# Reworked prologue: context transpose, K and V projections, weight splitting moved between engines, and new staging buffers for V

A Trainium2 kernel in raw Bass, reviewed for correctness before it was run.

## The reference

~~~python
import numpy as np
import jax
import jax.numpy as jnp
def _softmax(x, axis=-1):
    return jax.nn.softmax(x, axis=axis)
def _gelu(x):
    return jax.nn.gelu(x, approximate=True)
def _silu(x):
    return jax.nn.silu(x)
def _sigmoid(x):
    return jax.nn.sigmoid(x)
def _layernorm(x, axis=-1, eps=1e-05):
    m = jnp.mean(x, axis=axis, keepdims=True)
    v = jnp.var(x, axis=axis, keepdims=True)
    return (x - m) / jnp.sqrt(v + eps)
def _scatter_add(tgt, idx, src, axis=0):
    return tgt.at[idx].add(src)
def _segment_sum(src, seg, n):
    return jax.ops.segment_sum(src, seg, n)
kernel_name = 'mk_xattn_seq_d1_seqx_r2_9019f8'
def setup_inputs(seed: int=0):
    np.random.seed(seed)
    _w = jnp.asarray
    def _rec_inputs():
        import jax
        import jax.numpy as jnp
        _rk = jax.random.key(seed)
        x = -0.0003929 + 0.9999 * jax.random.normal(jax.random.fold_in(_rk, 1), (8, 1024, 1024), jnp.float32)
        _lenS = 1024 - jax.random.randint(jax.random.fold_in(_rk, 7), (8,), 0, max(1, 1024 // 4) + 1, jnp.int32)
        _lenS2 = 64 - jax.random.randint(jax.random.fold_in(_rk, 8), (8,), 0, max(1, 64 // 4) + 1, jnp.int32)
        _ctx_2048P = jax.random.normal(jax.random.fold_in(_rk, 11), (8, 16, 1024), jnp.float32)
        _ctx_2048c = jax.random.dirichlet(jax.random.fold_in(_rk, 511), 0.3 * jnp.ones((16,), jnp.float32), (8, 64))
        _ctx_2048t = jnp.einsum('bsk,bkd->bsd', _ctx_2048c, _ctx_2048P)
        _ctx_2048t = _ctx_2048t * jax.lax.rsqrt(jnp.mean(jnp.square(_ctx_2048t)) + 1e-12) * 0.953939
        ctx_2048 = -8.57375e-05 + 0.999917 * (_ctx_2048t + 0.3 * jax.random.normal(jax.random.fold_in(_rk, 611), (8, 64, 1024), jnp.float32))
        _validS = jnp.arange(1024)[None, :] < _lenS[:, None]
        _validS2 = jnp.arange(64)[None, :] < _lenS2[:, None]
        _causal = jnp.tril(jnp.ones((1024, 1024), dtype=bool))
        mask_BxS2_bf1 = jnp.ones((8, 64), dtype=bool)
        return (x, ctx_2048, mask_BxS2_bf1)
    x, ctx_2048, mask_BxS2_bf1 = _rec_inputs()
    def _L0_xattn_setup():
        import jax, jax.numpy as jnp
        import numpy as np
        HIDDEN = 1024
        HEADS = 16
        HEAD_DIM = HIDDEN // HEADS
        LN_EPS = 1e-05
        GATE_INIT = 0.5
        def _layer_norm(x, gamma, beta):
            mu = jnp.mean(x, axis=-1, keepdims=True)
            var = jnp.mean(jnp.square(x - mu), axis=-1, keepdims=True)
            return (x - mu) * jax.lax.rsqrt(var + LN_EPS) * gamma + beta
        key = jax.random.key(seed)
        ks = jax.random.split(key, 8)
        B, T_TEXT, T_AUDIO = (4, 1024, 750)
        s = 0.02
        return {'hidden_states': jax.random.normal(ks[0], (B, T_TEXT, HIDDEN), jnp.float32), 'audio_kv': jax.random.normal(ks[1], (B, T_AUDIO, HIDDEN), jnp.float32), 'audio_attention_mask': jnp.ones((B, T_AUDIO), dtype=bool), 'Wq': jax.random.normal(ks[2], (HIDDEN, HIDDEN), jnp.float32) * s, 'Wk': jax.random.normal(ks[3], (HIDDEN, HIDDEN), jnp.float32) * s, 'Wv': jax.random.normal(ks[4], (HIDDEN, HIDDEN), jnp.float32) * s, 'Wo': jax.random.normal(ks[5], (HIDDEN, HIDDEN), jnp.float32) * s, 'ln_gamma': jnp.ones((HIDDEN,), jnp.float32), 'ln_beta': jnp.zeros((HIDDEN,), jnp.float32), 'gate': jnp.array([GATE_INIT], jnp.float32)}
    _L0_xattn_all = _L0_xattn_setup()
    _L0_xattn_in = {k: v for k, v in _L0_xattn_all.items() if k in ('Wq', 'Wk', 'Wv', 'Wo', 'ln_gamma', 'ln_beta', 'gate')}
    del _L0_xattn_all
    return {'x': x, 'ctx_2048': ctx_2048, 'mask_BxS2_bf1': mask_BxS2_bf1, 'L0_xattn_Wq': _L0_xattn_in['Wq'], 'L0_xattn_Wk': _L0_xattn_in['Wk'], 'L0_xattn_Wv': _L0_xattn_in['Wv'], 'L0_xattn_Wo': _L0_xattn_in['Wo'], 'L0_xattn_ln_gamma': _L0_xattn_in['ln_gamma'], 'L0_xattn_ln_beta': _L0_xattn_in['ln_beta'], 'L0_xattn_gate': _L0_xattn_in['gate']}
def reference(x, ctx_2048, mask_BxS2_bf1, L0_xattn_Wq, L0_xattn_Wk, L0_xattn_Wv, L0_xattn_Wo, L0_xattn_ln_gamma, L0_xattn_ln_beta, L0_xattn_gate):
    import jax
    import jax.numpy as jnp
    def _L0_xattn_ref(hidden_states, audio_kv, audio_attention_mask, Wq, Wk, Wv, Wo, ln_gamma, ln_beta, gate):
        import jax, jax.numpy as jnp
        import numpy as np
        HIDDEN = 1024
        HEADS = 16
        HEAD_DIM = HIDDEN // HEADS
        LN_EPS = 1e-05
        GATE_INIT = 0.5
        def _layer_norm(x, gamma, beta):
            mu = jnp.mean(x, axis=-1, keepdims=True)
            var = jnp.mean(jnp.square(x - mu), axis=-1, keepdims=True)
            return (x - mu) * jax.lax.rsqrt(var + LN_EPS) * gamma + beta
        B, Tt, D = hidden_states.shape
        Ta = audio_kv.shape[1]
        scale = HEAD_DIM ** (-0.5)
        a = _layer_norm(audio_kv, ln_gamma, ln_beta)
        Q = (hidden_states @ Wq.T).reshape(B, Tt, HEADS, HEAD_DIM).transpose(0, 2, 1, 3)
        K = (a @ Wk.T).reshape(B, Ta, HEADS, HEAD_DIM).transpose(0, 2, 1, 3)
        V = (a @ Wv.T).reshape(B, Ta, HEADS, HEAD_DIM).transpose(0, 2, 1, 3)
        scores = jnp.einsum('bhtd,bhsd->bhts', Q, K) * scale
        mask = audio_attention_mask[:, None, None, :]
        scores = jnp.where(mask, scores, jnp.float32(-jnp.inf))
        attn = jax.nn.softmax(scores, axis=-1)
        out = jnp.einsum('bhts,bhsd->bhtd', attn, V)
        out = out.transpose(0, 2, 1, 3).reshape(B, Tt, D)
        out = out @ Wo.T
        return hidden_states + jnp.tanh(gate) * out
    x = _L0_xattn_ref(x, ctx_2048, mask_BxS2_bf1, L0_xattn_Wq, L0_xattn_Wk, L0_xattn_Wv, L0_xattn_Wo, L0_xattn_ln_gamma, L0_xattn_ln_beta, L0_xattn_gate)
    return x
_drawn_inputs = setup_inputs
def setup_inputs(seed=0):
    import zlib
    import numpy as np
    out = dict(_drawn_inputs(seed))
    spreads = {'L0_xattn_ln_gamma': (1.0, 0.6), 'L0_xattn_ln_beta': (0.0, 0.428)}
    factors = {'L0_xattn_Wq': 3.727, 'L0_xattn_Wk': 3.745}
    for name, (base, spread) in spreads.items():
        noise = np.random.default_rng([zlib.crc32(name.encode()), seed]).standard_normal(out[name].shape)
        drawn = base * np.exp(spread * noise) if base else spread * noise
        out[name] = jnp.asarray(drawn.astype(out[name].dtype))
    for name, factor in factors.items():
        out[name] = (out[name] * factor).astype(out[name].dtype)
    return out
~~~

## The kernel before

This version passed the check below.

~~~python
from contextlib import ExitStack
import concourse.bass as bass
from concourse import mybir
ALU = mybir.AluOpType
ACT = mybir.ActivationFunctionType
AX = mybir.AxisListType
F32 = mybir.dt.float32
F32R = mybir.dt.float32r
U8 = mybir.dt.uint8
P = 128
EPS = 1e-5
HEAD = 64
def xattn_kernel(nc, x, x_t, ctx_x, mask, wq_t, wk_t, wv_t, wo_t, gamma, beta, gate, out):
    rows, D = x.shape
    B, S = mask.shape
    T = rows // B
    TB = 512
    NBLK = T // TB
    NC = D // P
    UNITS = NBLK * NC
    TILES = T // P
    TPB = TB // P
    CT = B * S // P
    G = NC // 2
    GROUPS = TPB * 2
    WSLOTS = 4
    SCORES_LAG, TRANSPOSE_LAG, VALUES_LAG, STORE_LAG = 1, 2, 3, 4
    assert NBLK == 2 and NC == 8 and CT == 4 and B * S == TB
    k_scr = nc.dram_tensor("k_scratch", [P, NC, B * S], F32, kind="Internal").ap()
    vhi_scr = nc.dram_tensor("v_hi_scratch", [B * S, D], F32, kind="Internal").ap()
    vlo_scr = nc.dram_tensor("v_lo_scratch", [B * S, D], F32, kind="Internal").ap()
    ot_scr = nc.dram_tensor("o_t_scratch", [B * D, T], F32, kind="Internal").ap()
    with ExitStack() as ctx:
        def sb(name, shape, dt=F32):
            return ctx.enter_context(nc.sbuf_tensor(name, shape, dt))
        def sem(name):
            return ctx.enter_context(nc.semaphore(name))
        def sems(name, n):
            return [sem(f"{name}{i}") for i in range(n)]
        banks = ctx.enter_context(nc.psum_tensor("banks", [P, 8, 512], F32))
        w_hi = sb("w_hi", [P, NC, D], F32R)
        w_lo = sb("w_lo", [P, NC, D], F32R)
        act_in = sb("act_in", [P, NC, TB])
        act_hi = sb("act_hi", [P, 2, NC, TB], F32R)
        act_lo = sb("act_lo", [P, 2, NC, TB], F32R)
        w_stage = sb("w_stage", [P, WSLOTS, D])
        k_diag = sb("k_diag", [P, NC, P])
        v_diag_hi = sb("v_diag_hi", [P, NC, P], F32R)
        v_diag_lo = sb("v_diag_lo", [P, NC, P], F32R)
        q_t = sb("q_t", [P, 2, TB])
        probs = sb("probs", [P, 4, TB])
        p_hi = sb("p_hi", [P, 2, TB], F32R)
        p_lo = sb("p_lo", [P, 2, TB], F32R)
        o_t = sb("o_t", [P, 2, TB])
        ident = sb("ident", [P, P])
        mask_u8 = sb("mask_u8", [P, B, S], U8)
        mask_bias = sb("mask_bias", [P, B, S])
        gamma_s = sb("gamma_s", [P, NC])
        beta_s = sb("beta_s", [P, NC])
        gate_s = sb("gate_s", [P, 1])
        tanh_gate = sb("tanh_gate", [P, 1])
        neg_half = sb("neg_half", [P, 1])
        stats = sb("stats", [P, CT, 2, 6])
        mean_var = sb("mean_var", [P, CT, 2])
        var_eps = sb("var_eps", [P, CT])
        rstd = sb("rstd", [P, CT])
        neg_max = sb("neg_max", [P, 2, GROUPS])
        row_sum = sb("row_sum", [P, 2, GROUPS])
        row_rec = sb("row_rec", [P, 2, GROUPS])
        ctx_n = act_in[:].rearrange("p c t -> p (c t)").rearrange("p (i d) -> p i d", i=CT)
        a_hi, a_lo = act_hi[:, 1], act_lo[:, 1]
        ring_hi = act_hi[:, 0].rearrange("p c t -> p (c t)").rearrange("p (s d) -> p s d", s=WSLOTS)
        ring_lo = act_lo[:, 0].rearrange("p c t -> p (c t)").rearrange("p (s d) -> p s d", s=WSLOTS)
        out_hi = p_hi
        out_lo = p_lo
        res = [probs[:, 0:2, :], probs[:, 2:4, :], q_t[:, :, :], o_t[:, :, :]]
        consts_in = sem("consts_in")
        ident_zero = sem("ident_zero")
        ident_made = sem("ident_made")
        diag_zeroed = sem("diag_zeroed")
        mask_step = sem("mask_step")
        gate_ready = sem("gate_ready")
        ctx_in = sems("ctx_in", CT)
        stats_made = sem("stats_made")
        mean_made = sem("mean_made")
        var_added = sem("var_added")
        rstd_made = sem("rstd_made")
        normed = sem("normed")
        a_transposed = sem("a_transposed")
        a_scaled = sem("a_scaled")
        a_hi_made = sem("a_hi_made")
        a_lo_made = sem("a_lo_made")
        w_in = sems("w_in", WSLOTS)
        w_hi_made = sem("w_hi_made")
        w_lo_made = sem("w_lo_made")
        w_used = sem("w_used")
        k_copied = sem("k_copied")
        k_stored = sems("k_stored", 4)
        v_hi_copied = sem("v_hi_copied")
        v_lo_copied = sem("v_lo_copied")
        v_stored = sems("v_stored", 2)
        k_in = sems("k_in", G)
        v_in = sems("v_in", G)
        act_loaded = sems("act_loaded", NC)
        act_hi_made = sem("act_hi_made")
        act_lo_made = sem("act_lo_made")
        q_done = sem("q_done")
        q_copied = sem("q_copied")
        scores_done = sem("scores_done")
        masked = sem("masked")
        max_done = sem("max_done")
        shifted = sem("shifted")
        exp_done = sem("exp_done")
        sum_done = sem("sum_done")
        rec_done = sem("rec_done")
        probs_done = sem("probs_done")
        p_transposed = sem("p_transposed")
        p_hi_made = sem("p_hi_made")
        p_lo_made = sem("p_lo_made")
        o_done = sem("o_done")
        o_copied = sem("o_copied")
        o_stored = sems("o_stored", 2)
        res_in = sems("res_in", 4)
        out_done = sem("out_done")
        out_added = sem("out_added")
        out_stored = sems("out_stored", 4)
        def wait(eng, s, value):
            if not isinstance(value, int) or value > 0:
                eng.wait_ge(s, value)
        def steps(b, lags):
            for j in range(UNITS):
                for stage, lag in lags:
                    ju = j - lag
                    if ju >= 0:
                        stage(b, ju)
                    elif not isinstance(b, int) or b > 0:
                        stage(b - 1, ju + UNITS)
        def last_steps(lags):
            for j in range(max(lag for _, lag in lags)):
                for stage, lag in lags:
                    if j < lag:
                        stage(B - 1, j - lag + UNITS)
        def all_batches(eng, lags):
            steps(0, lags)
            with eng.Fori(1, B - 1) as b:
                steps(b, lags)
            steps(B - 1, lags)
            last_steps(lags)
        def weight_chunk(w):
            c = w % NC
            return (wk_t, wv_t, wq_t, wo_t)[w // NC][c * P:(c + 1) * P, :]
        def split_target(w):
            if w < 2 * NC:
                return ring_hi[:, w % WSLOTS, :], ring_lo[:, w % WSLOTS, :]
            return w_hi[:, w % NC, :], w_lo[:, w % NC, :]
        block = ctx.enter_context(nc.Block())
        @block.sync
        def _(sp):
            def load_weight(w):
                wait(sp, w_lo_made, w - WSLOTS + 1)
                sp.dma_start(w_stage[:, w % WSLOTS, :], weight_chunk(w)).then_inc(w_in[w % WSLOTS], 16)
            def load_act(b, blk, c, src):
                sp.dma_start(act_in[:, c, :], src[bass.ds(b * D + c * P, P), blk * TB:(blk + 1) * TB]
                             ).then_inc(act_loaded[c], 16)
            def load_k(b, q):
                for h in range(2):
                    r = slice(h * HEAD, (h + 1) * HEAD)
                    sp.dma_start(k_diag[r, 2 * q:2 * q + 2, r],
                                 k_scr[r, 2 * q:2 * q + 2, bass.ds(b * S, S)]).then_inc(k_in[q], 16)
            def load_v(b, q):
                for h in range(2):
                    r = slice(h * HEAD, (h + 1) * HEAD)
                    for diag, scr in ((v_diag_hi, vhi_scr), (v_diag_lo, vlo_scr)):
                        src = scr[bass.ds(b * S, S), 2 * q * P:(2 * q + 2) * P].rearrange(
                            "s (g e) -> s g e", g=2)[:, :, r]
                        sp.dma_start(diag[r, 2 * q:2 * q + 2, r].bitcast(F32), src).then_inc(v_in[q], 16)
            for i in range(CT):
                sp.dma_start(ctx_n[:, i, :], ctx_x[i * P:(i + 1) * P, :]).then_inc(ctx_in[i], 16)
            sp.dma_start(gamma_s[:], gamma).then_inc(consts_in, 16)
            sp.dma_start(beta_s[:], beta).then_inc(consts_in, 16)
            sp.dma_start(gate_s[:], gate.partition_broadcast(P)).then_inc(consts_in, 16)
            sp.dma_start(mask_u8[:], mask.partition_broadcast(P)).then_inc(consts_in, 16)
            for w in range(12):
                load_weight(w)
            for p in range(NC):
                sp.wait_ge(k_copied, p + 1)
                sp.dma_start(k_scr[:, p, :], probs[:, p % 4, :]).then_inc(k_stored[p % 4], 16)
            for w in range(12, 16):
                load_weight(w)
            sp.wait_ge(a_transposed, NC)
            for c in range(NC):
                load_act(0, 0, c, x_t)
            for w in range(16, 24):
                load_weight(w)
            for s in k_stored:
                sp.wait_ge(s, 32)
            sp.wait_ge(diag_zeroed, 3)
            for q in range(G):
                load_k(0, q)
            for i in range(2 * CT):
                sp.wait_ge(v_lo_copied, i + 1)
                r, cols = slice(i // 2 * P, (i // 2 + 1) * P), slice(i % 2 * 512, (i % 2 + 1) * 512)
                sp.dma_start(vhi_scr[r, cols], out_hi[:, i % 2, :].bitcast(F32)).then_inc(v_stored[i % 2], 16)
                sp.dma_start(vlo_scr[r, cols], out_lo[:, i % 2, :].bitcast(F32)).then_inc(v_stored[i % 2], 16)
            for s in v_stored:
                sp.wait_ge(s, 32 * CT)
            for q in range(G):
                load_v(0, q)
            for c in range(NC):
                sp.wait_ge(act_lo_made, c + 1)
                load_act(0, 1, c, x_t)
            for w in range(24, 24 + WSLOTS):
                load_weight(w)
            def store_o(b, j):
                u = b * UNITS + j
                sp.wait_ge(o_copied, u + 1)
                sp.dma_start(ot_scr[bass.ds(b * D + j % NC * P, P), j // NC * TB:(j // NC + 1) * TB],
                             o_t[:, j % 2, :]).then_inc(o_stored[j % 2], 16)
            def load_next_kv(b, j):
                if j < NC or j % 2 == 0 or (isinstance(b, int) and b == B - 1):
                    return
                sp.wait_ge(o_done, b * UNITS + j + 1)
                load_k(b + 1, (j - NC) // 2)
                load_v(b + 1, (j - NC) // 2)
            def load_block_after_next(b, j):
                blk, c = j // NC, j % NC
                sp.wait_ge(act_lo_made, (b * NBLK + blk + 1) * NC + c + 1)
                if isinstance(b, int) and b == B - 1:
                    sp.wait_ge(o_stored[c % 2], 16 * ((blk * NC + c) // 2 + 1))
                    load_act(0, blk, c, ot_scr)
                else:
                    load_act(b + 1, blk, c, x_t)
            all_batches(sp, [(load_block_after_next, 0), (store_o, STORE_LAG), (load_next_kv, STORE_LAG)])
            for w in range(24 + WSLOTS, 32):
                load_weight(w)
            for s in o_stored:
                sp.wait_ge(s, 16 * B * UNITS // 2)
            def load_res(b, j):
                v = b * TILES + j
                if isinstance(b, int) and b == 0 and j < 4:
                    sp.wait_ge(p_transposed, B * UNITS)
                else:
                    sp.wait_ge(out_stored[j % 4], 16 * (b * (TILES // 4) + j // 4))
                sp.dma_start(res[j % 4], x[bass.ds(v * P, P), :].rearrange("p (a n) -> p a n", a=2)
                             ).then_inc(res_in[j % 4], 16)
            def load_out_block(b, j):
                blk = j // TPB
                if isinstance(b, int) and b == B - 1:
                    return
                for c in (2 * (j % TPB), 2 * (j % TPB) + 1):
                    sp.wait_ge(act_lo_made, ((B + b) * NBLK + blk + 1) * NC + c + 1)
                    load_act(b + 1, blk, c, ot_scr)
            def store_out(b, j):
                v = b * TILES + j
                sp.wait_ge(out_added, v + 1)
                sp.dma_start(out[bass.ds(v * P, P), :].rearrange("p (a n) -> p a n", a=2), res[j % 4]
                             ).then_inc(out_stored[j % 4], 16)
            def out_batch(b):
                last = isinstance(b, int) and b == B - 1
                for j in range(TILES):
                    if j + 2 < TILES:
                        load_res(b, j + 2)
                    elif not last:
                        load_res(b + 1, j + 2 - TILES)
                    load_out_block(b, j)
                    store_out(b, j)
            load_res(0, 0)
            load_res(0, 1)
            out_batch(0)
            with sp.Fori(1, B - 1) as b:
                out_batch(b)
            out_batch(B - 1)
            for s in out_stored:
                sp.wait_ge(s, 16 * B * TILES // 4)
        @block.gpsimd
        def _(pool):
            nc.gpsimd.memset(ident[:], 0.0).then_inc(ident_zero, 1)
            pool.wait_ge(ident_zero, 1)
            nc.gpsimd.affine_select(out=ident[:], in_=ident[:], compare_op=ALU.not_equal, fill=1.0, base=0,
                                    pattern=[[-1, P]], channel_multiplier=1).then_inc(ident_made, 1)
            nc.gpsimd.memset(neg_half[:], -0.5).then_inc(ident_zero, 1)
            nc.gpsimd.memset(k_diag[:], 0.0).then_inc(diag_zeroed, 1)
            nc.gpsimd.memset(v_diag_hi[:].bitcast(F32), 0.0).then_inc(diag_zeroed, 1)
            nc.gpsimd.memset(v_diag_lo[:].bitcast(F32), 0.0).then_inc(diag_zeroed, 1)
            pool.wait_ge(ident_zero, 2)
            for i in range(CT):
                pool.wait_ge(var_added, i + 1)
                nc.gpsimd.tensor_tensor(rstd[:, i:i + 1], var_eps[:, i:i + 1], neg_half[:], ALU.pow
                                        ).then_inc(rstd_made, 1)
            def split_lo(n, par, c):
                pool.wait_ge(act_hi_made, n * NC + c + 1)
                nc.gpsimd.tensor_tensor(act_lo[:, par, c, :], act_in[:, c, :], act_hi[:, par, c, :].bitcast(F32),
                                        ALU.subtract).then_inc(act_lo_made, 1)
            for c in range(NC):
                split_lo(0, 0, c)
            def normalise(b, j):
                u = b * UNITS + j
                pr = probs[:, j % 4, :].rearrange("p (g s) -> p g s", s=S)
                rec = row_rec[:, j % 2, :].unsqueeze(2).to_broadcast([P, GROUPS, S])
                pool.wait_ge(rec_done, u + 1)
                nc.gpsimd.tensor_tensor(pr, pr, rec, ALU.mult).then_inc(probs_done, 1)
            def split_next(b, j):
                split_lo(b * NBLK + j // NC + 1, (j // NC + 1) % 2, j % NC)
            all_batches(pool, [(split_next, 0), (normalise, TRANSPOSE_LAG)])
            def out_batch(b):
                for j in range(TILES):
                    blk = j // TPB
                    if isinstance(b, int) and b == B - 1 and blk == 1:
                        continue
                    for c in (2 * (j % TPB), 2 * (j % TPB) + 1):
                        split_lo((B + b) * NBLK + blk + 1, (blk + 1) % 2, c)
            with pool.Fori(0, B - 1) as b:
                out_batch(b)
            out_batch(B - 1)
        @block.scalar
        def _(act):
            def split_weight_hi(w):
                act.wait_ge(w_in[w % WSLOTS], 16 * (w // WSLOTS + 1))
                if w < 2 * NC:
                    wait(act, w_used, w - WSLOTS + 1)
                nc.scalar.copy(split_target(w)[0], w_stage[:, w % WSLOTS, :]).then_inc(w_hi_made, 1)
            def split_hi(n, par, c):
                nc.scalar.copy(act_hi[:, par, c, :], act_in[:, c, :]).then_inc(act_hi_made, 1)
            act.wait_ge(consts_in, 64)
            nc.scalar.activation(tanh_gate[:], gate_s[:], ACT.Tanh).then_inc(gate_ready, 1)
            for w in range(WSLOTS):
                split_weight_hi(w)
            for c in range(NC):
                act.wait_ge(a_scaled, c + 1)
                nc.scalar.copy(a_hi[:, c, :], q_t[:, c % 2, :]).then_inc(a_hi_made, 1)
            for w in range(WSLOTS, NC):
                split_weight_hi(w)
            split_weight_hi(NC)
            split_weight_hi(NC + 1)
            for p in range(NC):
                act.wait_ge(w_used, NC)
                if p >= 4:
                    act.wait_ge(k_stored[p % 4], 16)
                nc.scalar.mul(probs[:, p % 4, :], banks[:, p, :], HEAD ** -0.5).then_inc(k_copied, 1)
            for w in range(NC + 2, 24):
                split_weight_hi(w)
            for c in range(NC):
                act.wait_ge(act_loaded[c], 16)
                act.wait_ge(w_used, 13 + c // 2)
                split_hi(0, 0, c)
            for i in range(2 * CT):
                act.wait_ge(w_used, 2 * NC)
                if i >= 2:
                    act.wait_ge(v_stored[i % 2], 32 * (i // 2))
                nc.scalar.copy(out_hi[:, i % 2, :], banks[:, i, :]).then_inc(v_hi_copied, 1)
            def copy_q(b, j):
                u = b * UNITS + j
                act.wait_ge(q_done, u + 1)
                wait(act, scores_done, u - 1)
                nc.scalar.copy(q_t[:, j % 2, :], banks[:, j % 2, :]).then_inc(q_copied, 1)
            def split_next(b, j):
                n = b * NBLK + j // NC
                act.wait_ge(act_loaded[j % NC], 16 * (n + 2))
                if j % NC == 0:
                    if isinstance(b, int) and b == 0 and j == 0:
                        act.wait_ge(w_used, 2 * NC)
                    else:
                        act.wait_ge(q_done, n * NC)
                split_hi(n + 1, (j // NC + 1) % 2, j % NC)
            def exponential(b, j):
                u = b * UNITS + j
                act.wait_ge(shifted, u + 1)
                nc.scalar.activation(probs[:, j % 4, :], probs[:, j % 4, :], ACT.Exp).then_inc(exp_done, 1)
            def split_p_hi(b, j):
                u = b * UNITS + j
                act.wait_ge(p_transposed, u + 1)
                wait(act, o_done, u - 1)
                if isinstance(b, int) and b == 0 and j < 2:
                    act.wait_ge(v_stored[j], 32 * CT)
                nc.scalar.copy(p_hi[:, j % 2, :], banks[:, 4 + j % 2, :]).then_inc(p_hi_made, 1)
            def copy_o(b, j):
                u = b * UNITS + j
                act.wait_ge(o_done, u + 1)
                wait(act, o_stored[j % 2], b * (16 * UNITS // 2) + 16 * (j // 2))
                nc.scalar.copy(o_t[:, j % 2, :], banks[:, 6 + j % 2, :]).then_inc(o_copied, 1)
            all_batches(act, [(copy_q, 1), (split_p_hi, VALUES_LAG), (split_next, 0),
                              (copy_o, STORE_LAG), (exponential, SCORES_LAG)])
            act.wait_ge(q_done, B * UNITS)
            for w in range(24, 32):
                split_weight_hi(w)
            def out_batch(b):
                for j in range(TILES):
                    blk = j // TPB
                    if isinstance(b, int) and b == B - 1 and blk == 1:
                        continue
                    n = (B + b) * NBLK + blk
                    for c in (2 * (j % TPB), 2 * (j % TPB) + 1):
                        act.wait_ge(act_loaded[c], 16 * (n + 2))
                        if c == 0:
                            if isinstance(b, int) and b == 0 and j == 0:
                                act.wait_ge(q_done, B * UNITS)
                            else:
                                act.wait_ge(out_done, (b * NBLK + blk) * TPB)
                        split_hi(n + 1, (blk + 1) % 2, c)
            out_batch(0)
            with act.Fori(1, B - 1) as b:
                out_batch(b)
            out_batch(B - 1)
        @block.vector
        def _(dve):
            dve.wait_ge(consts_in, 64)
            bias_flat, mask_flat = mask_bias[:], mask_u8[:]
            nc.vector.tensor_scalar(bias_flat, mask_flat, -1.0, 3e38, ALU.add, ALU.mult).then_inc(mask_step, 1)
            dve.wait_ge(mask_step, 1)
            nc.vector.tensor_scalar(bias_flat, bias_flat, 3e38, None, ALU.mult).then_inc(mask_step, 1)
            for i in range(CT):
                dve.wait_ge(ctx_in[i], 16)
                for h in range(2):
                    nc.vector.bn_stats(stats[:, i, h, :], ctx_n[:, i, h * 512:(h + 1) * 512]).then_inc(stats_made, 1)
                dve.wait_ge(stats_made, 2 * i + 2)
                nc.vector.bn_aggr(mean_var[:, i, :], stats[:, i, :, :]).then_inc(mean_made, 1)
                dve.wait_ge(mean_made, i + 1)
                nc.vector.tensor_scalar(var_eps[:, i:i + 1], mean_var[:, i, 1:2], EPS, None, ALU.add
                                        ).then_inc(var_added, 1)
            for i in range(CT):
                dve.wait_ge(rstd_made, i + 1)
                nc.vector.tensor_scalar(ctx_n[:, i, :], ctx_n[:, i, :], mean_var[:, i, 0:1], rstd[:, i:i + 1],
                                        ALU.subtract, ALU.mult).then_inc(normed, 1)
            def split_weight_lo(w):
                hi, lo = split_target(w)
                dve.wait_ge(w_hi_made, w + 1)
                nc.vector.tensor_tensor(lo, w_stage[:, w % WSLOTS, :], hi.bitcast(F32), ALU.subtract
                                        ).then_inc(w_lo_made, 1)
            for w in range(WSLOTS):
                split_weight_lo(w)
            for c in range(NC):
                dve.wait_ge(a_transposed, c + 1)
                if c >= 2:
                    dve.wait_ge(a_lo_made, c - 1)
                nc.vector.tensor_scalar(q_t[:, c % 2, :], banks[:, c, :], gamma_s[:, c:c + 1], beta_s[:, c:c + 1],
                                        ALU.mult, ALU.add).then_inc(a_scaled, 1)
                dve.wait_ge(a_hi_made, c + 1)
                nc.vector.tensor_tensor(a_lo[:, c, :], q_t[:, c % 2, :], a_hi[:, c, :].bitcast(F32), ALU.subtract
                                        ).then_inc(a_lo_made, 1)
            for w in range(WSLOTS, 24):
                split_weight_lo(w)
            for i in range(2 * CT):
                dve.wait_ge(v_hi_copied, i + 1)
                nc.vector.tensor_tensor(out_lo[:, i % 2, :], banks[:, i, :], out_hi[:, i % 2, :].bitcast(F32),
                                        ALU.subtract).then_inc(v_lo_copied, 1)
            def split_p_lo(b, j):
                u = b * UNITS + j
                dve.wait_ge(p_hi_made, u + 1)
                nc.vector.tensor_tensor(p_lo[:, j % 2, :], banks[:, 4 + j % 2, :], p_hi[:, j % 2, :].bitcast(F32),
                                        ALU.subtract).then_inc(p_lo_made, 1)
            def grouped(j):
                return probs[:, j % 4, :].rearrange("p (g s) -> p g s", s=S)
            def sum_rows(b, j):
                u = b * UNITS + j
                dve.wait_ge(exp_done, u + 1)
                nc.vector.reduce_sum(row_sum[:, j % 2, :], grouped(j), AX.X).then_inc(sum_done, 1)
            def invert_sums(b, j):
                u = b * UNITS + j
                dve.wait_ge(sum_done, u + 1)
                wait(dve, probs_done, u - 1)
                nc.vector.reciprocal(row_rec[:, j % 2, :], row_sum[:, j % 2, :]).then_inc(rec_done, 1)
            def mask_scores(b, j):
                u = b * UNITS + j
                dve.wait_ge(scores_done, u + 1)
                wait(dve, p_transposed, u - 3)
                if isinstance(b, int) and b == 0 and j < 4:
                    dve.wait_ge(k_stored[j], 32)
                bias = mask_bias[:, bass.ds(b, 1), :].to_broadcast([P, GROUPS, S])
                scores = banks[:, 2 + j % 2, :].rearrange("p (g s) -> p g s", s=S)
                nc.vector.tensor_tensor(grouped(j), scores, bias, ALU.add).then_inc(masked, 1)
            def row_max(b, j):
                u = b * UNITS + j
                dve.wait_ge(masked, u + 1)
                nc.vector.tensor_reduce(neg_max[:, j % 2, :], grouped(j), AX.X, ALU.max, negate=True
                                        ).then_inc(max_done, 1)
            def shift(b, j):
                u = b * UNITS + j
                dve.wait_ge(max_done, u + 1)
                top = neg_max[:, j % 2, :].unsqueeze(2).to_broadcast([P, GROUPS, S])
                nc.vector.tensor_tensor(grouped(j), grouped(j), top, ALU.add).then_inc(shifted, 1)
            all_batches(dve, [(sum_rows, TRANSPOSE_LAG), (split_p_lo, VALUES_LAG), (invert_sums, TRANSPOSE_LAG),
                              (mask_scores, SCORES_LAG), (row_max, SCORES_LAG), (shift, SCORES_LAG)])
            for w in range(24, 32):
                split_weight_lo(w)
            def out_batch(b):
                for j in range(TILES):
                    v = b * TILES + j
                    if isinstance(b, int) and b == 0 and j == 0:
                        dve.wait_ge(gate_ready, 1)
                    dve.wait_ge(out_done, v + 1)
                    dve.wait_ge(res_in[j % 4], 16 * (b * (TILES // 4) + j // 4 + 1))
                    k = 2 * (j % 4)
                    nc.vector.scalar_tensor_tensor(out=res[j % 4], in0=banks[:, k:k + 2, :], scalar=tanh_gate[:, 0:1],
                                                   in1=res[j % 4], op0=ALU.mult, op1=ALU.add).then_inc(out_added, 1)
            out_batch(0)
            with dve.Fori(1, B - 1) as b:
                out_batch(b)
            out_batch(B - 1)
        @block.tensor
        def _(pe):
            def product(to, w_parts, m_parts, first, last):
                (wh, wl), (mh, ml) = w_parts, m_parts
                pe.matmul(to, wl, mh, start=first, stop=False)
                pe.matmul(to, wh, ml, start=False, stop=False)
                return pe.matmul(to, wh, mh, start=False, stop=last)
            pe.wait_ge(ident_made, 1)
            for i in range(CT):
                pe.wait_ge(normed, i + 1)
                for c in range(NC):
                    t = pe.transpose(banks[:, c, i * P:(i + 1) * P], ctx_n[:, i, c * P:(c + 1) * P], ident[:])
                    if i == CT - 1:
                        t.then_inc(a_transposed, 1)
            for c in range(NC):
                pe.wait_ge(w_lo_made, c + 1)
                pe.wait_ge(a_lo_made, c + 1)
                if c == 0:
                    pe.wait_ge(a_scaled, NC)
                for p in range(NC):
                    cols = slice(p * P, (p + 1) * P)
                    m = product(banks[:, p, :],
                                (ring_hi[:, c % WSLOTS, cols], ring_lo[:, c % WSLOTS, cols]),
                                (a_hi[:, c, :], a_lo[:, c, :]), c == 0, c == NC - 1)
                m.then_inc(w_used, 1)
            for c in range(NC):
                w = NC + c
                pe.wait_ge(w_lo_made, w + 1)
                for i in range(2 * CT):
                    if c == 0:
                        pe.wait_ge(k_copied, i + 1)
                    rows_, cols = slice(i // 2 * P, (i // 2 + 1) * P), slice(i % 2 * 512, (i % 2 + 1) * 512)
                    m = product(banks[:, i, :], (a_hi[:, c, rows_], a_lo[:, c, rows_]),
                                (ring_hi[:, w % WSLOTS, cols], ring_lo[:, w % WSLOTS, cols]), c == 0, c == NC - 1)
                m.then_inc(w_used, 1)
            def q_part(b, j, chunks):
                u, blk, p = b * UNITS + j, j // NC, j % NC
                n = b * NBLK + blk
                if 0 in chunks:
                    wait(pe, q_copied, u - 1)
                    if isinstance(b, int) and b == 0 and j < 2:
                        pe.wait_ge(v_lo_copied, j + 1)
                    if isinstance(b, int) and b == 0 and j == 0:
                        pe.wait_ge(w_lo_made, 3 * NC)
                for c in chunks:
                    if p == 0:
                        pe.wait_ge(act_lo_made, n * NC + c + 1)
                    cols = slice(p * P, (p + 1) * P)
                    m = product(banks[:, j % 2, :], (w_hi[:, c, cols], w_lo[:, c, cols]),
                                (act_hi[:, blk, c, :], act_lo[:, blk, c, :]), c == 0, c == NC - 1)
                if NC - 1 in chunks:
                    m.then_inc(q_done, 1)
            def q_first(b, j):
                q_part(b, j, range(0, NC // 2))
            def q_second(b, j):
                q_part(b, j, range(NC // 2, NC))
            def scores(b, j):
                u, p = b * UNITS + j, j % NC
                pe.wait_ge(q_copied, u + 1)
                wait(pe, masked, u - 1)
                if isinstance(b, int) and b == 0 and j < 2:
                    pe.wait_ge(v_lo_copied, 3 + j)
                if j < NC and p % 2 == 0:
                    pe.wait_ge(k_in[p // 2], 32 * b + 32)
                for t in range(TPB):
                    cols = slice(t * P, (t + 1) * P)
                    m = pe.matmul(banks[:, 2 + j % 2, cols], q_t[:, j % 2, cols], k_diag[:, p, :],
                                  start=True, stop=True)
                m.then_inc(scores_done, 1)
            def transpose_p(b, j):
                u = b * UNITS + j
                pe.wait_ge(probs_done, u + 1)
                wait(pe, p_lo_made, u - 1)
                if isinstance(b, int) and b == 0 and j < 2:
                    pe.wait_ge(v_lo_copied, 5 + j)
                for t in range(TPB):
                    cols = slice(t * P, (t + 1) * P)
                    m = pe.transpose(banks[:, 4 + j % 2, cols], probs[:, j % 4, cols], ident[:])
                m.then_inc(p_transposed, 1)
            def values(b, j):
                u, p = b * UNITS + j, j % NC
                pe.wait_ge(p_lo_made, u + 1)
                wait(pe, o_copied, u - 1)
                if isinstance(b, int) and b == 0 and j < 2:
                    pe.wait_ge(v_lo_copied, 7 + j)
                if j < NC and p % 2 == 0:
                    pe.wait_ge(v_in[p // 2], 64 * b + 64)
                product(banks[:, 6 + j % 2, :], (v_diag_hi[:, p, :], v_diag_lo[:, p, :]),
                        (p_hi[:, j % 2, :], p_lo[:, j % 2, :]), True, True).then_inc(o_done, 1)
            all_batches(pe, [(q_first, 0), (scores, SCORES_LAG), (values, VALUES_LAG), (q_second, 0),
                             (transpose_p, TRANSPOSE_LAG)])
            def out_batch(b):
                for j in range(TILES):
                    v, blk, t = b * TILES + j, j // TPB, j % TPB
                    n = (B + b) * NBLK + blk
                    first = isinstance(b, int) and b == 0 and j == 0
                    wait(pe, out_added, v - 3)
                    if first:
                        pe.wait_ge(o_copied, B * UNITS)
                    for c in range(NC):
                        if t == 0:
                            pe.wait_ge(act_lo_made, n * NC + c + 1)
                        if first:
                            pe.wait_ge(w_lo_made, 3 * NC + c + 1)
                        rows_ = slice(t * P, (t + 1) * P)
                        for h in range(2):
                            cols = slice(h * 512, (h + 1) * 512)
                            m = product(banks[:, 2 * (j % 4) + h, :],
                                        (act_hi[:, blk, c, rows_], act_lo[:, blk, c, rows_]),
                                        (w_hi[:, c, cols], w_lo[:, c, cols]), c == 0, c == NC - 1)
                    m.then_inc(out_done, 1)
            out_batch(0)
            with pe.Fori(1, B - 1) as b:
                out_batch(b)
            out_batch(B - 1)
def kernel(x, ctx_2048, mask_BxS2_bf1, L0_xattn_Wq, L0_xattn_Wk, L0_xattn_Wv, L0_xattn_Wo,
           L0_xattn_ln_gamma, L0_xattn_ln_beta, L0_xattn_gate):
    import numpy as np
    import concourse.bacc as bacc
    from concourse.bass_utils import run_bass_kernel_spmd
    x = np.asarray(x)
    b, t, d = x.shape
    def laid(a):
        return np.ascontiguousarray(a)
    arrays = {
        "x": laid(x.reshape(b * t, d)),
        "x_t": laid(x.transpose(0, 2, 1).reshape(b * d, t)),
        "ctx_x": laid(np.asarray(ctx_2048).reshape(-1, d)),
        "mask": laid(np.asarray(mask_BxS2_bf1)),
        "wq_t": laid(np.asarray(L0_xattn_Wq).T),
        "wk_t": laid(np.asarray(L0_xattn_Wk).T),
        "wv_t": laid(np.asarray(L0_xattn_Wv).T),
        "wo_t": laid(np.asarray(L0_xattn_Wo).T),
        "gamma": laid(np.asarray(L0_xattn_ln_gamma).reshape(-1, P).T),
        "beta": laid(np.asarray(L0_xattn_ln_beta).reshape(-1, P).T),
        "gate": laid(np.asarray(L0_xattn_gate)),
    }
    nc = bacc.Bacc("TRN2", target_bir_lowering=False, num_devices=1)
    args = [nc.dram_tensor(name, a.shape, mybir.dt.from_np(a.dtype), kind="ExternalInput").ap()
            for name, a in arrays.items()]
    out = nc.dram_tensor("out", (b * t, d), F32, kind="ExternalOutput").ap()
    xattn_kernel(nc, *args, out)
    r = run_bass_kernel_spmd(nc, [arrays], core_ids=[0])
    return r.results[0]["out"].reshape(b, t, d)
~~~

## The change

The change shortens the phase before the attention loop. Wk goes straight into `w_hi`/`w_lo`, GpSimd takes over the low halves of Wk and Wv, and the K projection runs in two halves of four PSUM banks. Context transposes rotate through banks 4 to 7, so the first K half can accumulate in banks 0 to 3 while later chunks are still being transposed and scaled. V is evacuated through eight separate hi and lo buffers taken from idle SBUF, so no V copy waits for a V store to drain.

~~~diff
--- before.py
+++ after.py
@@ -70,10 +70,12 @@
         ctx_n = act_in[:].rearrange("p c t -> p (c t)").rearrange("p (i d) -> p i d", i=CT)
         a_hi, a_lo = act_hi[:, 1], act_lo[:, 1]
         ring_hi = act_hi[:, 0].rearrange("p c t -> p (c t)").rearrange("p (s d) -> p s d", s=WSLOTS)
         ring_lo = act_lo[:, 0].rearrange("p c t -> p (c t)").rearrange("p (s d) -> p s d", s=WSLOTS)
-        out_hi = p_hi
-        out_lo = p_lo
+        stage_slots = w_stage[:].rearrange("p s (h t) -> p (s h) t", h=2)
+        v_out_hi = [stage_slots[:, i, :] for i in range(2 * CT)]
+        v_out_lo = [probs[:, i, :] for i in range(4)] + [o_t[:, i, :] for i in range(2)] + \
+                   [p_hi[:, i, :].bitcast(F32) for i in range(2)]
         res = [probs[:, 0:2, :], probs[:, 2:4, :], q_t[:, :, :], o_t[:, :, :]]
         consts_in = sem("consts_in")
         ident_zero = sem("ident_zero")
         ident_made = sem("ident_made")
@@ -91,15 +93,17 @@
         a_hi_made = sem("a_hi_made")
         a_lo_made = sem("a_lo_made")
         w_in = sems("w_in", WSLOTS)
         w_hi_made = sem("w_hi_made")
-        w_lo_made = sem("w_lo_made")
-        w_used = sem("w_used")
+        kv_lo_made = sem("kv_lo_made")
+        qo_lo_made = sem("qo_lo_made")
+        k_done = sem("k_done")
+        wv_used = sem("wv_used")
         k_copied = sem("k_copied")
         k_stored = sems("k_stored", 4)
         v_hi_copied = sem("v_hi_copied")
         v_lo_copied = sem("v_lo_copied")
-        v_stored = sems("v_stored", 2)
+        v_stored = sem("v_stored")
         k_in = sems("k_in", G)
         v_in = sems("v_in", G)
         act_loaded = sems("act_loaded", NC)
         act_hi_made = sem("act_hi_made")
@@ -149,16 +153,19 @@
         def weight_chunk(w):
             c = w % NC
             return (wk_t, wv_t, wq_t, wo_t)[w // NC][c * P:(c + 1) * P, :]
         def split_target(w):
-            if w < 2 * NC:
+            if NC <= w < 2 * NC:
                 return ring_hi[:, w % WSLOTS, :], ring_lo[:, w % WSLOTS, :]
             return w_hi[:, w % NC, :], w_lo[:, w % NC, :]
         block = ctx.enter_context(nc.Block())
         @block.sync
         def _(sp):
             def load_weight(w):
-                wait(sp, w_lo_made, w - WSLOTS + 1)
+                if w - WSLOTS >= 2 * NC:
+                    sp.wait_ge(qo_lo_made, w - WSLOTS - 2 * NC + 1)
+                else:
+                    wait(sp, kv_lo_made, w - WSLOTS + 1)
                 sp.dma_start(w_stage[:, w % WSLOTS, :], weight_chunk(w)).then_inc(w_in[w % WSLOTS], 16)
             def load_act(b, blk, c, src):
                 sp.dma_start(act_in[:, c, :], src[bass.ds(b * D + c * P, P), blk * TB:(blk + 1) * TB]
                              ).then_inc(act_loaded[c], 16)
@@ -179,19 +186,17 @@
             sp.dma_start(gamma_s[:], gamma).then_inc(consts_in, 16)
             sp.dma_start(beta_s[:], beta).then_inc(consts_in, 16)
             sp.dma_start(gate_s[:], gate.partition_broadcast(P)).then_inc(consts_in, 16)
             sp.dma_start(mask_u8[:], mask.partition_broadcast(P)).then_inc(consts_in, 16)
-            for w in range(12):
+            for w in range(13):
                 load_weight(w)
             for p in range(NC):
                 sp.wait_ge(k_copied, p + 1)
                 sp.dma_start(k_scr[:, p, :], probs[:, p % 4, :]).then_inc(k_stored[p % 4], 16)
-            for w in range(12, 16):
-                load_weight(w)
             sp.wait_ge(a_transposed, NC)
             for c in range(NC):
                 load_act(0, 0, c, x_t)
-            for w in range(16, 24):
+            for w in range(13, 24):
                 load_weight(w)
             for s in k_stored:
                 sp.wait_ge(s, 32)
             sp.wait_ge(diag_zeroed, 3)
@@ -199,12 +204,11 @@
                 load_k(0, q)
             for i in range(2 * CT):
                 sp.wait_ge(v_lo_copied, i + 1)
                 r, cols = slice(i // 2 * P, (i // 2 + 1) * P), slice(i % 2 * 512, (i % 2 + 1) * 512)
-                sp.dma_start(vhi_scr[r, cols], out_hi[:, i % 2, :].bitcast(F32)).then_inc(v_stored[i % 2], 16)
-                sp.dma_start(vlo_scr[r, cols], out_lo[:, i % 2, :].bitcast(F32)).then_inc(v_stored[i % 2], 16)
-            for s in v_stored:
-                sp.wait_ge(s, 32 * CT)
+                sp.dma_start(vhi_scr[r, cols], v_out_hi[i]).then_inc(v_stored, 16)
+                sp.dma_start(vlo_scr[r, cols], v_out_lo[i]).then_inc(v_stored, 16)
+            sp.wait_ge(v_stored, 64 * CT)
             for q in range(G):
                 load_v(0, q)
             for c in range(NC):
                 sp.wait_ge(act_lo_made, c + 1)
@@ -278,16 +282,22 @@
             pool.wait_ge(ident_zero, 1)
             nc.gpsimd.affine_select(out=ident[:], in_=ident[:], compare_op=ALU.not_equal, fill=1.0, base=0,
                                     pattern=[[-1, P]], channel_multiplier=1).then_inc(ident_made, 1)
             nc.gpsimd.memset(neg_half[:], -0.5).then_inc(ident_zero, 1)
-            nc.gpsimd.memset(k_diag[:], 0.0).then_inc(diag_zeroed, 1)
-            nc.gpsimd.memset(v_diag_hi[:].bitcast(F32), 0.0).then_inc(diag_zeroed, 1)
-            nc.gpsimd.memset(v_diag_lo[:].bitcast(F32), 0.0).then_inc(diag_zeroed, 1)
             pool.wait_ge(ident_zero, 2)
             for i in range(CT):
                 pool.wait_ge(var_added, i + 1)
                 nc.gpsimd.tensor_tensor(rstd[:, i:i + 1], var_eps[:, i:i + 1], neg_half[:], ALU.pow
                                         ).then_inc(rstd_made, 1)
+            for w in range(2 * NC):
+                if w == NC:
+                    nc.gpsimd.memset(k_diag[:], 0.0).then_inc(diag_zeroed, 1)
+                    nc.gpsimd.memset(v_diag_hi[:].bitcast(F32), 0.0).then_inc(diag_zeroed, 1)
+                    nc.gpsimd.memset(v_diag_lo[:].bitcast(F32), 0.0).then_inc(diag_zeroed, 1)
+                hi, lo = split_target(w)
+                pool.wait_ge(w_hi_made, w + 1)
+                nc.gpsimd.tensor_tensor(lo, w_stage[:, w % WSLOTS, :], hi.bitcast(F32), ALU.subtract
+                                        ).then_inc(kv_lo_made, 1)
             def split_lo(n, par, c):
                 pool.wait_ge(act_hi_made, n * NC + c + 1)
                 nc.gpsimd.tensor_tensor(act_lo[:, par, c, :], act_in[:, c, :], act_hi[:, par, c, :].bitcast(F32),
                                         ALU.subtract).then_inc(act_lo_made, 1)
@@ -315,10 +325,12 @@
         @block.scalar
         def _(act):
             def split_weight_hi(w):
                 act.wait_ge(w_in[w % WSLOTS], 16 * (w // WSLOTS + 1))
-                if w < 2 * NC:
-                    wait(act, w_used, w - WSLOTS + 1)
+                if NC + WSLOTS <= w < 2 * NC:
+                    act.wait_ge(wv_used, w - NC - WSLOTS + 1)
+                elif w == 2 * NC:
+                    act.wait_ge(k_done, 2)
                 nc.scalar.copy(split_target(w)[0], w_stage[:, w % WSLOTS, :]).then_inc(w_hi_made, 1)
             def split_hi(n, par, c):
                 nc.scalar.copy(act_hi[:, par, c, :], act_in[:, c, :]).then_inc(act_hi_made, 1)
             act.wait_ge(consts_in, 64)
@@ -327,28 +339,30 @@
                 split_weight_hi(w)
             for c in range(NC):
                 act.wait_ge(a_scaled, c + 1)
                 nc.scalar.copy(a_hi[:, c, :], q_t[:, c % 2, :]).then_inc(a_hi_made, 1)
-            for w in range(WSLOTS, NC):
+                if c < NC - WSLOTS:
+                    split_weight_hi(WSLOTS + c)
+            def copy_k(half):
+                act.wait_ge(k_done, half + 1)
+                for p in range(4 * half, 4 * half + 4):
+                    if p >= 4:
+                        act.wait_ge(k_stored[p % 4], 16)
+                    nc.scalar.mul(probs[:, p % 4, :], banks[:, p, :], HEAD ** -0.5).then_inc(k_copied, 1)
+            copy_k(0)
+            for w in range(NC, NC + WSLOTS):
                 split_weight_hi(w)
-            split_weight_hi(NC)
-            split_weight_hi(NC + 1)
-            for p in range(NC):
-                act.wait_ge(w_used, NC)
-                if p >= 4:
-                    act.wait_ge(k_stored[p % 4], 16)
-                nc.scalar.mul(probs[:, p % 4, :], banks[:, p, :], HEAD ** -0.5).then_inc(k_copied, 1)
-            for w in range(NC + 2, 24):
+            copy_k(1)
+            for w in range(NC + WSLOTS, 3 * NC):
                 split_weight_hi(w)
             for c in range(NC):
                 act.wait_ge(act_loaded[c], 16)
-                act.wait_ge(w_used, 13 + c // 2)
+                act.wait_ge(wv_used, 5 + c // 2)
                 split_hi(0, 0, c)
+            act.wait_ge(wv_used, NC)
+            act.wait_ge(qo_lo_made, NC)
             for i in range(2 * CT):
-                act.wait_ge(w_used, 2 * NC)
-                if i >= 2:
-                    act.wait_ge(v_stored[i % 2], 32 * (i // 2))
-                nc.scalar.copy(out_hi[:, i % 2, :], banks[:, i, :]).then_inc(v_hi_copied, 1)
+                nc.scalar.copy(v_out_hi[i].bitcast(F32R), banks[:, i, :]).then_inc(v_hi_copied, 1)
             def copy_q(b, j):
                 u = b * UNITS + j
                 act.wait_ge(q_done, u + 1)
                 wait(act, scores_done, u - 1)
@@ -357,9 +371,9 @@
                 n = b * NBLK + j // NC
                 act.wait_ge(act_loaded[j % NC], 16 * (n + 2))
                 if j % NC == 0:
                     if isinstance(b, int) and b == 0 and j == 0:
-                        act.wait_ge(w_used, 2 * NC)
+                        act.wait_ge(wv_used, NC)
                     else:
                         act.wait_ge(q_done, n * NC)
                 split_hi(n + 1, (j // NC + 1) % 2, j % NC)
             def exponential(b, j):
@@ -369,10 +383,10 @@
             def split_p_hi(b, j):
                 u = b * UNITS + j
                 act.wait_ge(p_transposed, u + 1)
                 wait(act, o_done, u - 1)
-                if isinstance(b, int) and b == 0 and j < 2:
-                    act.wait_ge(v_stored[j], 32 * CT)
+                if isinstance(b, int) and b == 0 and j == 0:
+                    act.wait_ge(v_stored, 64 * CT)
                 nc.scalar.copy(p_hi[:, j % 2, :], banks[:, 4 + j % 2, :]).then_inc(p_hi_made, 1)
             def copy_o(b, j):
                 u = b * UNITS + j
                 act.wait_ge(o_done, u + 1)
@@ -424,11 +438,9 @@
             def split_weight_lo(w):
                 hi, lo = split_target(w)
                 dve.wait_ge(w_hi_made, w + 1)
                 nc.vector.tensor_tensor(lo, w_stage[:, w % WSLOTS, :], hi.bitcast(F32), ALU.subtract
-                                        ).then_inc(w_lo_made, 1)
-            for w in range(WSLOTS):
-                split_weight_lo(w)
+                                        ).then_inc(qo_lo_made, 1)
             for c in range(NC):
                 dve.wait_ge(a_transposed, c + 1)
                 if c >= 2:
                     dve.wait_ge(a_lo_made, c - 1)
@@ -436,13 +448,15 @@
                                         ALU.mult, ALU.add).then_inc(a_scaled, 1)
                 dve.wait_ge(a_hi_made, c + 1)
                 nc.vector.tensor_tensor(a_lo[:, c, :], q_t[:, c % 2, :], a_hi[:, c, :].bitcast(F32), ALU.subtract
                                         ).then_inc(a_lo_made, 1)
-            for w in range(WSLOTS, 24):
+            for w in range(2 * NC, 3 * NC):
                 split_weight_lo(w)
+            for s in k_stored:
+                dve.wait_ge(s, 32)
             for i in range(2 * CT):
                 dve.wait_ge(v_hi_copied, i + 1)
-                nc.vector.tensor_tensor(out_lo[:, i % 2, :], banks[:, i, :], out_hi[:, i % 2, :].bitcast(F32),
+                nc.vector.tensor_tensor(v_out_lo[i].bitcast(F32R), banks[:, i, :], v_out_hi[i],
                                         ALU.subtract).then_inc(v_lo_copied, 1)
             def split_p_lo(b, j):
                 u = b * UNITS + j
                 dve.wait_ge(p_hi_made, u + 1)
@@ -462,10 +476,10 @@
             def mask_scores(b, j):
                 u = b * UNITS + j
                 dve.wait_ge(scores_done, u + 1)
                 wait(dve, p_transposed, u - 3)
-                if isinstance(b, int) and b == 0 and j < 4:
-                    dve.wait_ge(k_stored[j], 32)
+                if isinstance(b, int) and b == 0 and j == 0:
+                    dve.wait_ge(v_stored, 64 * CT)
                 bias = mask_bias[:, bass.ds(b, 1), :].to_broadcast([P, GROUPS, S])
                 scores = banks[:, 2 + j % 2, :].rearrange("p (g s) -> p g s", s=S)
                 nc.vector.tensor_tensor(grouped(j), scores, bias, ALU.add).then_inc(masked, 1)
             def row_max(b, j):
@@ -503,44 +517,53 @@
                 pe.matmul(to, wl, mh, start=first, stop=False)
                 pe.matmul(to, wh, ml, start=False, stop=False)
                 return pe.matmul(to, wh, mh, start=False, stop=last)
             pe.wait_ge(ident_made, 1)
-            for i in range(CT):
-                pe.wait_ge(normed, i + 1)
-                for c in range(NC):
-                    t = pe.transpose(banks[:, c, i * P:(i + 1) * P], ctx_n[:, i, c * P:(c + 1) * P], ident[:])
-                    if i == CT - 1:
-                        t.then_inc(a_transposed, 1)
-            for c in range(NC):
-                pe.wait_ge(w_lo_made, c + 1)
-                pe.wait_ge(a_lo_made, c + 1)
-                if c == 0:
-                    pe.wait_ge(a_scaled, NC)
-                for p in range(NC):
+            def transpose_context(c):
+                if c >= 4:
+                    pe.wait_ge(a_scaled, c - 3)
+                for i in range(CT):
+                    if c == 0:
+                        pe.wait_ge(normed, i + 1)
+                    t = pe.transpose(banks[:, 4 + c % 4, i * P:(i + 1) * P], ctx_n[:, i, c * P:(c + 1) * P], ident[:])
+                t.then_inc(a_transposed, 1)
+            def k_chunk(half, c):
+                if half == 0:
+                    pe.wait_ge(kv_lo_made, c + 1)
+                    pe.wait_ge(a_lo_made, c + 1)
+                for p in range(4 * half, 4 * half + 4):
                     cols = slice(p * P, (p + 1) * P)
-                    m = product(banks[:, p, :],
-                                (ring_hi[:, c % WSLOTS, cols], ring_lo[:, c % WSLOTS, cols]),
+                    m = product(banks[:, p, :], (w_hi[:, c, cols], w_lo[:, c, cols]),
                                 (a_hi[:, c, :], a_lo[:, c, :]), c == 0, c == NC - 1)
-                m.then_inc(w_used, 1)
+                if c == NC - 1:
+                    m.then_inc(k_done, 1)
+            for c in range(4):
+                transpose_context(c)
+            for c in range(NC):
+                k_chunk(0, c)
+                if c < 4:
+                    transpose_context(4 + c)
+            for c in range(NC):
+                k_chunk(1, c)
             for c in range(NC):
                 w = NC + c
-                pe.wait_ge(w_lo_made, w + 1)
+                pe.wait_ge(kv_lo_made, w + 1)
                 for i in range(2 * CT):
                     if c == 0:
                         pe.wait_ge(k_copied, i + 1)
                     rows_, cols = slice(i // 2 * P, (i // 2 + 1) * P), slice(i % 2 * 512, (i % 2 + 1) * 512)
                     m = product(banks[:, i, :], (a_hi[:, c, rows_], a_lo[:, c, rows_]),
                                 (ring_hi[:, w % WSLOTS, cols], ring_lo[:, w % WSLOTS, cols]), c == 0, c == NC - 1)
-                m.then_inc(w_used, 1)
+                m.then_inc(wv_used, 1)
             def q_part(b, j, chunks):
                 u, blk, p = b * UNITS + j, j // NC, j % NC
                 n = b * NBLK + blk
                 if 0 in chunks:
                     wait(pe, q_copied, u - 1)
                     if isinstance(b, int) and b == 0 and j < 2:
                         pe.wait_ge(v_lo_copied, j + 1)
                     if isinstance(b, int) and b == 0 and j == 0:
-                        pe.wait_ge(w_lo_made, 3 * NC)
+                        pe.wait_ge(qo_lo_made, NC)
                 for c in chunks:
                     if p == 0:
                         pe.wait_ge(act_lo_made, n * NC + c + 1)
                     cols = slice(p * P, (p + 1) * P)
@@ -598,9 +621,9 @@
                     for c in range(NC):
                         if t == 0:
                             pe.wait_ge(act_lo_made, n * NC + c + 1)
                         if first:
-                            pe.wait_ge(w_lo_made, 3 * NC + c + 1)
+                            pe.wait_ge(qo_lo_made, NC + c + 1)
                         rows_ = slice(t * P, (t + 1) * P)
                         for h in range(2):
                             cols = slice(h * 512, (h + 1) * 512)
                             m = product(banks[:, 2 * (j % 4) + h, :],
~~~

## The check

The check is the build for the chip, then a run in the instruction-level simulator with its race detector on. The run must end, and the outputs must be finite and agree with the reference within bounds. The ways it can end:

A. it passes
B. a data race: two accesses to the same memory (SBUF, PSUM or DRAM) that nothing orders, a PSUM bank conflict among them
C. a semaphore race: a wait that different increments can meet, or an increment or clear that is not ordered with a wait and can change what the wait sees
D. deadlock or hang: instructions wait on each other for ever, whether the build finds the cycle, the simulator stops, or the run times out
E. NaN or inf turns up in an output or on the way
F. wrong values: finite, but they differ from the reference by more than the check allows
G. a read of memory that was never written or still holds another tile's data, or an access out of bounds
H. the build refuses the kernel: no space, an operand or instruction that the hardware rules do not allow, or a check of the builder such as low-precision accumulation
I. the chip stops the program with an error

## The review, before the run

**PSUM banks in the context phase (least trusted).** The writer moved. PE now runs `pe.transpose(banks[:, 4 + c % 4, i * P:(i + 1) * P], ...)`, so chunks 0 to 3 land in banks 4 to 7 and chunks 4 to 7 land in banks 4 to 7 again.

The reader is the DVE scale step, and its line lies between two hunks of the diff, so it is unchanged: `nc.vector.tensor_scalar(q_t[:, c % 2, :], banks[:, c, :], gamma_s[:, c:c + 1], ...)`. Bank by chunk:
- c = 0..3: PE writes banks 4, 5, 6, 7; DVE reads 0, 1, 2, 3.
- c = 4..7: PE writes banks 4, 5, 6, 7; DVE reads 4, 5, 6, 7.

The first four chunks therefore read the wrong bank. PE's wait `pe.wait_ge(a_scaled, c - 3)` before it reuses bank 4 shows that the reader was meant to use `4 + c % 4`.

At c = 0, DVE waits `a_transposed >= 1` and reads bank 0. Nothing has written bank 0 by then. Its first writer is `k_chunk(0, 0)`, which waits `a_lo_made >= 1`, and that comes after this very read. So the read is of never-written PSUM, which the simulator fills with NaN. The NaN would go into `q_t`, `a_hi`, `a_lo` and every K and V product.

A second consequence follows at c = 1..3. `k_chunk(0, 0)` needs only `a_lo_made >= 1` and `kv_lo_made >= 1`, then writes banks 0 to 3. DVE's reads of banks 1 to 3 come after its first `a_lo_made` increment, and nothing orders them against those matmuls. That is a data race, but it comes later than the c = 0 read.

**Weight counts, safe.** ACT increments `w_hi_made` in order 0..23. Pool makes lo 0..15 (`kv_lo_made` to 16) and DVE makes 16..23 (`qo_lo_made` to 8). `load_weight(19)` waits for kv 16, `load_weight(20)` for qo 1, and `load_weight(24)` for qo 5. Each matches the lo of w - 4. Each semaphore has a single producer.

**`w_hi`/`w_lo` reuse by Wq, safe.** ACT waits `k_done` 2 before w = 16, after PE's last K matmul. DVE follows through `w_hi_made`.

**Wv ring, safe.** `wv_used >= w - 11` guards slots for w = 12..15, and `wv_used >= 5 + c // 2` guards the activation overwrite.

**K halves, safe.** Half 1 writes banks 4 to 7 after half 0 has waited `a_lo_made` 8, so the scale reads are finished. `copy_k(1)` waits `k_stored[p % 4]` 16. V waits `k_copied` per bank.

**V staging, safe.** `w_stage` is free after `qo_lo_made` 8, and SP loads w = 24 only after `v_stored` 256 (16 DMAs of 16). `probs` is free after each `k_stored` reaches 32. Later writers of `probs`, `p_hi` and `o_t` come after `v_stored` 256, through `mask_scores`, `split_p_hi` and ACT order for `copy_o`.

**Deadlock, none found.** `load_weight(12)` needs lo 8, which needs `copy_k(0)`, which needs only Wk and the context. The K stores follow it in SP order. V chunk 0 needs both K halves and slot 8, both available.

**Shapes and dtypes, safe.** `"p s (h t) -> p (s h) t"` merges into 8 runs of 512. The F32/F32R bitcasts keep size. GpSimd touches SBUF only.

The earliest bad event is the c = 0 read of bank 0. It is an unwritten read; the remaining doubt is whether it is reported as such, as NaN, or overtaken by the race on banks 1 to 3.

A 3%, B 22%, C 1%, D 2%, E 27%, F 3%, G 40%, H 1%, I 1%.

Forecast: G.

## The result

The version read memory that it had not written, or went out of bounds.

~~~text
RuntimeError: Attempt to read data for psum tensor banks (id: 1) accessed memory that's uninitialized
~~~

## The repair

A later version passed the same check. Against the failing version:

~~~diff
--- before.py
+++ after.py
@@ -444,7 +444,7 @@
                 dve.wait_ge(a_transposed, c + 1)
                 if c >= 2:
                     dve.wait_ge(a_lo_made, c - 1)
-                nc.vector.tensor_scalar(q_t[:, c % 2, :], banks[:, c, :], gamma_s[:, c:c + 1], beta_s[:, c:c + 1],
+                nc.vector.tensor_scalar(q_t[:, c % 2, :], banks[:, 4 + c % 4, :], gamma_s[:, c:c + 1], beta_s[:, c:c + 1],
                                         ALU.mult, ALU.add).then_inc(a_scaled, 1)
                 dve.wait_ge(a_hi_made, c + 1)
                 nc.vector.tensor_tensor(a_lo[:, c, :], q_t[:, c % 2, :], a_hi[:, c, :].bitcast(F32), ALU.subtract
~~~

## Why

The fault is one consumer left on the old bank map. The old code transposed context chunk c into bank c, and the DVE read it there. The new `transpose_context` writes `banks[:, 4 + c % 4, i * P:(i + 1) * P]`, but the scale step on the Vector engine still reads `banks[:, c, :]`.

PE fills banks 4, 5, 6, 7 for c = 0..3, and DVE reads banks 0, 1, 2, 3. For c = 4..7 the expression `4 + c % 4` equals c, so both sides agree and half of the loop is right.

The first wrong read, at c = 0, goes as follows:

- DVE passes `dve.wait_ge(a_transposed, c + 1)`, which PE has met by finishing chunk 0 in bank 4.
- DVE reads all 512 columns of bank 0.
- The first writer of bank 0 is `k_chunk(0, 0)`, behind `pe.wait_ge(a_lo_made, c + 1)`. That increment comes from the DVE subtract later in the same trip, after `dve.wait_ge(a_hi_made, c + 1)`. ACT raises `a_hi_made` only after `a_scaled`, the semaphore that the faulty read itself raises.

So bank 0 cannot have been written when it is read, whatever the timing. This is the first read of `banks` in the program, and it fits the message `Attempt to read data for psum tensor banks (id: 1) accessed memory that's uninitialized`.

Two further defects hang on the same line. After the first `a_lo_made`, PE may write banks 0 to 3 in `k_chunk(0, 0)` while DVE reads banks 1 to 3 with nothing between them. Chunks 0 to 3 would also be overwritten in banks 4 to 7 without ever being read, because `pe.wait_ge(a_scaled, c - 3)` counts reads of the wrong banks.

The repair changes only the DVE operand to `banks[:, 4 + c % 4, :]`. That is a cure, not a silencer:

- The reader now takes the bank that PE filled.
- `a_scaled >= c - 3` now means that the bank about to be reused has been read.
- DVE no longer touches banks 0 to 3 in this phase, so the race with the first K half goes too.
- The second K half, which writes banks 4 to 7, follows `a_lo_made` 8 and hence all eight reads.

The gamma and beta columns on the changed line, and the second printed line of that call, are the same as before. The weight splits, semaphores, V staging and K halves were not touched by the repair, and the later version passed with them.

The message names neither the instruction nor the bank. Bank 0 at c = 0 comes from the ordering above and from the repair. Whether the race detector would have reported banks 1 to 3 had the first read been allowed was not run.

## On a chip

Yes, it would do harm: the Trainium skill's PSUM page says that nothing resets PSUM between executes and that a fresh process reads 0.0. Bank 0 would therefore give zeros or stale data instead of context chunk 0, and K and V would come out wrong. The reads of banks 1 to 3 can also overlap matmul writes to the same banks, which that page says raises `PSUM_COLLISION` and returns wrong data.

## The review in hindsight

The review found the fault and chose the right letter. The deciding step was to look up the DVE line that falls between two hunks and tabulate bank by chunk for writer and reader. It then showed that bank 0's first writer waits on an increment that comes after the read.

One flaw is in the weighting. That same argument makes the unwritten read certain and earlier than the race on banks 1 to 3, yet the race kept 22%. NaN kept 27% on the supposition that the value would travel on into `q_t`; the run stopped at the read itself.

## What to carry to other kernels

When a change moves a producer to other PSUM banks or slots, list every reader of that buffer, also those on lines the diff does not show, and tabulate index by trip for both sides. Test the low trips as well as the high ones: `c` and `4 + c % 4` agree for half of this loop. A wait for reuse, such as `a_scaled >= c - 3`, protects a bank only if the step it counts really reads that bank or is ordered after the read of that bank.
